# A change to a kernel

A Trainium2 kernel in raw Bass. Each change is traced through the code before it is run; then its result is given, and at the end why.

## The kernel

This version passes the check below. Parts that the changes do not touch are left out, as marked.

~~~python
from contextlib import ExitStack
import concourse.bass as bass
from concourse import mybir
F32 = mybir.dt.float32
U8 = mybir.dt.uint8
BF16 = mybir.dt.bfloat16
F16 = mybir.dt.float16
I32 = mybir.dt.int32
U32 = mybir.dt.uint32
ALU = mybir.AluOpType
ACT = mybir.ActivationFunctionType
P = 128
# ... lines 13 to 15 left out
TOP_K_EXPERTS = 8
MASKED = -1e35
FLOOR = -1e30
REMOVED = -3e38
N_BANKS = 8
BANK = 512
SLOTS = 96
# ... lines 23 to 32 stand in the diff
    C = ctx_in.shape[2]
    NT = B * S // P
    HB = S // P
    NE0, _, GU = gate_up.shape
    I0 = GU // 2
    KC = D // P
    IC = I0 // P
    T = B * S
    NE, I1, _ = w_down.shape
    HALF = T // 2
    TE = HALF // NE0
    TOPK = max(1, int(S * TOP_K_RATIO))
    ROUNDS = -(-TOPK // 8)
    SIM_SCALE = 1.0 / (float(C // HEADS0) ** 0.5 * HEADS0)
    SCORE_SCALE = float(C) ** -0.5
# ... lines 48 to 60 stand in the diff
        def sem(name):
            return stack.enter_context(nc.semaphore(name))
        ident = sb("ident", [P, P])
        xs = sb("xs", [P, NT, D])
        ctx_rows = sb("ctx_rows", [P, NT, C])
        ctx_t = sb("ctx_t", [C, T])
# ... lines 67 to 69 left out
        proj_rows = sb("proj_t", [P, 4, T])
        proj_t = proj_rows[0:C]
        sim = sb("sim", [P, NT, S])
        work = sb("work", [P, NT, S])
        top8 = sb("top8", [P, NT, ROUNDS, 8])
        adj = sb("adj", [P, NT, S])
# ... lines 76 to 95 left out
        base = sb("base", [P, NT, D])
        xn = sb("xn", [P, NT, D])
        xn_t = sb("xn_t", [P, KC, T])
# ... lines 99 to 110 left out
        router = sb("router", [P, KC, NE])
        logits = sb("logits", [P, NT, NE])
        logits_left = sb("logits_left", [P, NT, NE])
        l_top = sb("l_top", [P, NT, TOP_K_EXPERTS])
        l_neg = sb("l_neg", [P, NT])
# ... lines 116 to 137 stand in the diff
        over_end = sb("over_end", [P, NE])
        list_scratch = sb("list_scratch", [P, 3, NE])
        row_id = sb("row_id", [P, 1])
        slot_row = sb("slot_row", [P, SUBS])
        expert_id = sb("expert_id", [P, NE])
        over_of = sb("over_of", [P, 4])
# ... lines 144 to 169 stand in the diff
        bank_filled = sem("bank_filled")
        evac = {who: sem(who + "_evac") for who in ("act", "dve")}
        tanh_ready = sem("tanh_ready")
        coef_ready = sem("coef_ready")
        dve_step = sem("dve_step")
        pen_step, pen_ready = sem("pen_step"), sem("pen_ready")
        sig_ready, adj_ready = sem("sig_ready"), sem("adj_ready")
        base_ready = sem("base_ready")
        var_ready, rstd_ready, shift_ready = sem("var_ready"), sem("rstd_ready"), sem("shift_ready")
        top8_ready, rest_ready = sem("top8_ready"), sem("rest_ready")
        ab_ready = sem("ab_ready")
        xn_ready = sem("xn_ready")
        h0_ready = sem("h0_ready")
        ebias_ready, exp_ready, dead_ready = sem("ebias_ready"), sem("exp_ready"), sem("dead_ready")
        l_neg_ready, e_ready, rw_ready = sem("l_neg_ready"), sem("e_ready"), sem("rw_ready")
        consts_ready, rows_ready, rows_cleared = sem("consts_ready"), sem("rows_ready"), sem("rows_cleared")
        x3_ready, x_rows_ready = sem("x3_ready"), sem("x_rows_ready")
        chosen_ready, place_ready, over_diag_ready, over_ready = sem("chosen_ready"), sem("place_ready"), sem("over_diag_ready"), sem("over_ready")
        placed = [sem(f"placed{b}") for b in range(B)]
        x_landed = [sem(f"x_landed{n}") for n in range(X_RING)]
        w_landed = [sem(f"w_landed{n}") for n in range(W_RING)]
        scattered = [sem(f"scattered{n}") for n in range(Y_RING)]
        xt_filled, xt_copied, gu_filled = sem("xt_filled"), sem("xt_copied"), sem("gu_filled")
# ... lines 193 to 200 stand in the diff
            fills.append((name, engine))
            return len(fills) - 1
        F_CTX, F_PROJ, F_SIM, F_SCORE = {}, {}, {}, {}
# ... lines 204 to 206 left out
        F_SIM[0], F_SIM[1] = add_fill("sim", "dve"), add_fill("sim", "act")
        F_CTX[1] = add_fill("ctx", "act")
        F_PROJ[0, 1], F_PROJ[1, 1] = add_fill("q0", "act"), add_fill("k0", "act")
        F_SIM[2], F_SIM[3] = add_fill("sim", "act"), add_fill("sim", "act")
# ... lines 211 to 253 left out
        F_OVER = add_fill("over", "dve")
# ... lines 255 to 258 left out
        def bank(i):
            return psum[:, i % N_BANKS, :]
# ... lines 261 to 263 left out
        def tiles_of(b):
            return range(0, NT) if b is None else range(b * HB, (b + 1) * HB)
# ... lines 266 to 274 left out
        def need(eng, semaphore, n):
            if not (isinstance(n, int) and n <= 0):
                eng.wait_ge(semaphore, n)
# ... lines 278 to 282 left out
        SCATTERED = [16 * SUBS * len(range(n, UNITS, Y_RING)) for n in range(Y_RING)]
        block = stack.enter_context(nc.Block())
        @block.sync
        def _(sp):
# ... lines 287 to 292 left out
            sp.dma_start(gates[:, 0:2], g_xattn.rearrange("(a n) -> a n", a=1).to_broadcast([P, 2])).then_inc(ld["gates"], 16)
            sp.dma_start(gates[:, 2:4], g_ffn.rearrange("(a n) -> a n", a=1).to_broadcast([P, 2])).then_inc(ld["gates"], 16)
            sp.dma_start(gates[:, 4:5], gamma_raw.to_broadcast([P, 1])).then_inc(ld["gates"], 16)
            sp.dma_start(mask_s8[:], mask_ss.rearrange("(h p) m -> p h m", p=P)).then_inc(ld["ms"], 16)
            sp.dma_start(mask_b8[:].rearrange("p b s -> p (b s)"), mask_bs.rearrange("(a b) s -> a (b s)", a=1).to_broadcast([P, B * S])).then_inc(ld["mb"], 16)
            for e in range(NE0):
                sp.dma_start(gu_w[:, e], gate_up[e].rearrange("(k p) n -> p k n", p=P)).then_inc(ld["gu"], 16)
# ... lines 300 to 309 stand in the diff
                sp.dma_start(wgu[:, n].rearrange("p k n -> p (k n)"), w_gate_up[(e + 1) % NE]).then_inc(w_landed[n], 16)
                sp.dma_start(wd[:, n], w_down[(e + 1) % NE]).then_inc(w_landed[n], 16)
            def load_rows(e):
                n = e % X_RING
                need(sp, xt_copied, e - X_RING + 1)
                sp.dma_start(x_slots[n][0:SLOTS].rearrange("p i d -> p (i d)"),
                             by_expert[e + 1, 0:CAP * ROW].rearrange("(p n) -> p n", p=SLOTS)).then_inc(x_landed[n], 16)
            emptied(sp, F_SCORE[B - 1])
            for e in range(W_RING):
                load_weights(e)
            total_over = load_over(sp)
            for b in range(B):
                sp.wait_ge(placed[b], 16 * HB * TOP_K_EXPERTS)
            for e in range(X_RING):
                load_rows(e)
            for e in range(UNITS):
                if e + W_RING <= UNITS:
                    load_weights(e + W_RING)
                if e + X_RING < UNITS:
                    load_rows(e + X_RING)
            with sp.Fori(0, total_over) as j:
                first = sp.value_load(over_first[0:1, bass.ds(j, 1)], min_val=0, max_val=NE * T)
                e = load_over_expert(sp, j + 1)
                sp.wait_ge(xt_copied, j + UNITS)
                sp.dma_start(x_slots[LAST_X][0:SLOTS].rearrange("p i d -> p (i d)"),
                             rows_dram[bass.ds(first, CAP)].rearrange("(p i) d -> p (i d)", p=SLOTS)).then_inc(over_x, 16)
                sp.wait_ge(y_filled, j + (UNITS + 1))
# ... lines 337 to 350 stand in the diff
            sp.wait_ge(stored, 16 * NT)
            sp.wait_ge(w_landed[LAST_W], total_over * 32 + LAST_W_LANDED)
            sp.sem_inc(over_begun, 1)
        @block.gpsimd
        def _(pool):
            pool.memset(ident[:], 0.0).then_inc(ident_zero, 1)
            pool.wait_ge(ident_zero, 1)
# ... lines 358 to 364 stand in the diff
            pool.memset(ones_f[:], 1.0).then_inc(consts_ready, 1)
            pool.iota(row_id[:], [[0, 1]], base=0, channel_multiplier=1, allow_small_or_imprecise_dtypes=True).then_inc(consts_ready, 1)
# ... lines 367 to 374 stand in the diff
            pool.tensor_scalar(pen_s[:], mask_s8[:], MASKED, None, ALU.mult).then_inc(pen_step, 1)
            pool.wait_ge(ld["mb"], 16)
            pool.tensor_scalar(pen_b[:], mask_b8[:], MASKED, None, ALU.mult).then_inc(pen_step, 1)
            pool.wait_ge(pen_step, 3)
            for b in range(B):
                for h in range(HB):
                    pool.tensor_tensor(pen[:, b * HB + h], pen_s[:, h], pen_b[:, b], ALU.add).then_inc(pen_ready, 1)
            def inverse_deviation(n, b):
                tiles, count = span(b), layernorm_count(n, b)
                pool.wait_ge(var_ready, count)
                pool.tensor_tensor(rstd[:, n, tiles], var_eps[:, n, tiles], minus_half[:, tiles], ALU.pow).then_inc(rstd_ready, 1)
                pool.wait_ge(rstd_ready, count)
                pool.tensor_tensor(shift[:, n, tiles], neg_mean[:, n, tiles], rstd[:, n, tiles], ALU.mult).then_inc(shift_ready, 1)
            def up_times_silu(half, experts):
                for e in experts:
# ... lines 390 to 393 left out
                    pool.tensor_tensor(h0_t[:, q % 2].rearrange("p i t -> p (i t)"), silu0[:, q % 2], up0[:, q % 2],
                                       ALU.mult).then_inc(h0_ready, 1)
# ... lines 396 to 398 left out
            pool.tensor_scalar(a_scale[:], rstd[:, 0], coef[:, 2:3], 1.0, ALU.mult, ALU.add).then_inc(ab_ready, 1)
            pool.tensor_scalar(a_shift[:], shift[:, 0], coef[:, 2:3], None, ALU.mult).then_inc(ab_ready, 1)
# ... lines 401 to 410 left out
            def place_rows(b, picked_from, picked_to):
                for n in range(picked_from, picked_to):
                    h, k = n // TOP_K_EXPERTS, n % TOP_K_EXPERTS
                    t = b * HB + h
# ... lines 415 to 420 stand in the diff
            PICKS = HB * TOP_K_EXPERTS
            place_rows(0, 0, 2)
            inverse_deviation(2, 2)
# ... lines 424 to 427 left out
            place_rows(0, 10, 13)
            inverse_deviation(3, 3)
            place_rows(0, 13, PICKS)
# ... lines 431 to 442 stand in the diff
                pool.wait_ge(y_ready, j + (UNITS + 1))
# ... lines 444 to 451 stand in the diff
                if i >= N_BANKS:
                    emptied(pe, i - N_BANKS)
            pe.wait_ge(ident_ready, 1)
            def transpose_ctx(half):
                begin(F_CTX[half])
                for t in range(NT // 2):
                    last = pe.transpose(bank(F_CTX[half])[0:C, t * P:(t + 1) * P], ctx_rows[:, half * (NT // 2) + t, :], ident[:])
                last.then_inc(bank_filled, 1)
            def project(w, half):
                i = F_PROJ[w, half]
                begin(i)
                pe.matmul(bank(i)[0:C, :], w_t[:, w, :], ctx_t[:, half * HALF:(half + 1) * HALF], start=True, stop=True).then_inc(bank_filled, 1)
# ... lines 464 to 496 left out
            def transpose_adj(b):
                i = F_ADJT[b]
                begin(i)
                pe.wait_ge(adj_ready, HB * (b + 1))
# ... lines 501 to 505 left out
            def transpose_normed(fill, rows, ready, b):
                i = fill[b]
                begin(i)
                pe.wait_ge(ready, HB * (b + 1))
# ... lines 510 to 523 left out
            def expert_gate_up0(q):
                half, e = q // NE0, q % NE0
# ... lines 526 to 585 left out
            def rank_rows(b):
# ... lines 587 to 589 left out
                for h in range(HB):
                    t = b * HB + h
                    at = bank(i)[:, h * NE:(h + 1) * NE]
                    for n in range(t):
# ... lines 594 to 600 stand in the diff
            transpose_y0(3)
            transpose_normed(F_XNT2, x_rows, x_rows_ready, 2)
            router_logits(2)
            transpose_normed(F_XNT2, x_rows, x_rows_ready, 3)
# ... lines 605 to 608 left out
            for t in range(NT):
                last = pe.matmul(bank(F_COUNT)[:, 0:NE], ones_b[:], chosen[:, t, :], start=t == 0, stop=t == NT - 1)
# ... lines 611 to 613 left out
            pe.matmul(bank(F_OVER)[:, 0:3 * P], ones_f[:], over_diag[:].rearrange("p n j -> p (n j)"), start=True, stop=True).then_inc(bank_filled, 1)
            emptied(pe, F_OVER)
            emptied(pe, F_LOGIT[B - 1])
            total_over = load_over(pe)
            def transpose_slots(e):
                n = e % X_RING
                pe.wait_ge(x_landed[n], 16 * (e // X_RING + 1))
# ... lines 621 to 653 left out
            with pe.Fori(0, total_over) as j:
                pe.wait_ge(over_x, j * 16 + 16)
                pe.wait_ge(xt_copied, j + UNITS)
                pe.sem_inc(over_begun, 1)
# ... lines 658 to 665 left out
                pe.sem_inc(over_begun, 1)
                for part in range(2):
                    for k in range(KC):
                        last = pe.matmul(psum[0:I1, 2 + LAST_TWO, part * CAP:(part + 1) * CAP], wgu[:, LAST_W, k, part * I1:(part + 1) * I1],
                                         x_slots_t[:, LAST_TWO, k, :], start=k == 0, stop=k == KC - 1)
                last.then_inc(gu_filled, 1)
                pe.wait_ge(h_ready, j + (UNITS + 1))
                pe.wait_ge(y_ready, j + UNITS)
                pe.sem_inc(over_begun, 1)
                for i in range(SUBS):
                    last = pe.matmul(psum[0:SLOTS, 4 + LAST_TWO, i * D:(i + 1) * D], h1_t[:, LAST_TWO, i * SLOTS:(i + 1) * SLOTS], wd[:, LAST_W, :],
                                     start=True, stop=True)
# ... lines 678 to 690 stand in the diff
                act.wait_ge(bank_filled, i + 1)
            def copy_ctx(half):
                filled(F_CTX[half])
                act.copy(ctx_t[:, half * HALF:(half + 1) * HALF], bank(F_CTX[half])[0:C, :]).then_inc(evac["act"], 1)
            def copy_projection(w, half):
                i = F_PROJ[w, half]
                filled(i)
                dst = proj_t[:, w, half * HALF:(half + 1) * HALF]
                if w < 2:
                    act.copy(dst, bank(i)[0:C, :]).then_inc(evac["act"], 1)
                else:
                    act.activation(dst, bank(i)[0:C, :], ACT.Identity, bias=bias1[:, w - 2:w - 1]).then_inc(evac["act"], 1)
            def copy_scaled(dst, fill, b, scale):
                filled(fill[b])
                act.mul(dst[:, span(b)].rearrange("p h s -> p (h s)"), bank(fill[b]), scale).then_inc(evac["act"], 1)
# ... lines 706 to 716 left out
            for b in range(B):
                emptied(act, F_SIM[b])
                act.activation(adj[:, span(b)], sim[:, span(b)], ACT.Sigmoid).then_inc(sig_ready, 1)
# ... lines 720 to 726 left out
            for t in range(NT):
                act.activation(base[:, t], xs[:, t], ACT.Identity, bias=a_shift[:, t:t + 1], scale=a_scale[:, t:t + 1]).then_inc(base_ready, 1)
            def normalise(n, b):
                act.wait_ge(shift_ready, layernorm_count(n, b))
                for t in tiles_of(b):
                    dst, ready = (x_rows[:, t, 0:D], x_rows_ready) if n == 3 else (xn[:, t], xn_ready)
                    act.activation(dst, xs[:, t], ACT.Identity, bias=shift[:, n, t:t + 1], scale=rstd[:, n, t:t + 1]).then_inc(ready, 1)
# ... lines 734 to 738 left out
            def evacuate_down(q):
                filled(F_DOWN[q])
                half, e = q // NE0, q % NE0
# ... lines 742 to 745 left out
            def silu_and_up0(q):
# ... lines 747 to 749 left out
                act.activation(silu0[:, q % 2], bank(F_GATE[q])[:, 0:IC * TE], ACT.Silu).then_inc(evac["act"], 1)
                filled(F_UP[q])
                act.copy(up0[:, q % 2], bank(F_UP[q])[:, 0:IC * TE]).then_inc(evac["act"], 1)
            def exp_scores(b):
                for t in tiles_of(b):
                    act.wait_ge(ebias_ready, t + 1)
                    act.activation(work[:, t], work[:, t], ACT.Exp, bias=exp_bias[:, t:t + 1], scale=rstd[:, 2, t:t + 1],
                                   accum_out=row_sum[:, t:t + 1]).then_inc(exp_ready, 1)
            def copy_logits(b):
                filled(F_LOGIT[b])
                act.copy(logits[:, span(b)].rearrange("p h n -> p (h n)"), bank(F_LOGIT[b])[:, 0:HB * NE]).then_inc(evac["act"], 1)
            def exp_logits(b):
                act.wait_ge(l_neg_ready, b + 1)
                for t in tiles_of(b):
                    act.activation(e_val[:, t], logits[:, t], ACT.Exp, bias=l_neg[:, t:t + 1]).then_inc(e_ready, 1)
# ... lines 765 to 783 left out
            act.preload_act_table(ACT.Silu)
# ... lines 785 to 788 left out
            silu_and_up0(NE0 + 2)
            evacuate_down(NE0 + 1)
            normalise(3, 1)
# ... lines 792 to 804 stand in the diff
            finish_x3(1)
            normalise(3, 2)
            evacuate_xnt(F_XNT2, False, 2)
# ... lines 808 to 811 left out
            exp_logits(2)
            copy_logits(3)
            exp_logits(3)
            finish_x3(3)
            act.preload_act_table(ACT.Silu)
            total_over = load_over(act)
            def silu_gate(e):
                act.wait_ge(gu_filled, e + 1)
                need(act, h_ready, e - 1)
                act.activation(silu1[:, e % 2], psum[0:I1, 2 + e % 2, 0:CAP], ACT.Silu).then_inc(silu1_ready, 1)
            def copy_y(e):
# ... lines 823 to 829 stand in the diff
                    copy_y(e - 1)
            copy_y(UNITS - 1)
            with act.Fori(0, total_over) as j:
                act.wait_ge(gu_filled, j + (UNITS + 1))
                act.wait_ge(h_ready, j + UNITS)
# ... lines 835 to 841 stand in the diff
            def link(ins):
                steps[0] += 1
                ins.then_inc(dve_step, 1)
                dve.wait_ge(dve_step, steps[0])
            def filled(i):
                dve.wait_ge(bank_filled, i + 1)
            def statistics(n, b):
                tiles, both = tiles_of(b), span(b)
                for t in tiles:
                    last = dve.bn_stats(stats[:, t], xs[:, t])
                link(last)
# ... lines 853 to 856 left out
                dve.tensor_scalar(var_eps[:, n, both], mv[:, n, both, 1], EPS, None, ALU.add).then_inc(var_ready, 1)
            filled(F_W)
            dve.tensor_copy(w_t[:].rearrange("p w c -> p (w c)"), bank(F_W)[0:C, 0:4 * C]).then_inc(evac["dve"], 1)
            filled(F_PROJ[1, 0])
            dve.tensor_copy(proj_t[:, 1, 0:HALF], bank(F_PROJ[1, 0])[0:C, :]).then_inc(evac["dve"], 1)
            filled(F_SIM[0])
            dve.tensor_scalar(sim[:, 0:HB, :].rearrange("p h s -> p (h s)"), bank(F_SIM[0]), SIM_SCALE, None,
                              ALU.mult).then_inc(evac["dve"], 1)
            def keep_top(b):
                emptied(dve, F_SIM[b])
                tiles = range(b * HB, (b + 1) * HB)
                for r in range(ROUNDS):
                    for t in tiles:
                        if r:
                            dve.wait_ge(rest_ready, t % HB + 1 + HB * ((ROUNDS - 1) * b + r - 1))
                        dve.max(top8[:, t, r], (work if r else sim)[:, t]).then_inc(top8_ready, 1)
                    if r < ROUNDS - 1:
                        for t in tiles:
                            dve.wait_ge(top8_ready, t % HB + 1 + HB * (ROUNDS * b + r))
                            dve.match_replace(work[:, t], top8[:, t, r], (work if r else sim)[:, t], REMOVED).then_inc(rest_ready, 1)
                dve.wait_ge(top8_ready, HB * ROUNDS * (b + 1))
                dve.wait_ge(sig_ready, b + 1)
                for t in tiles:
                    kth = top8[:, t, (TOPK - 1) // 8, (TOPK - 1) % 8:(TOPK - 1) % 8 + 1]
                    dve.scalar_tensor_tensor(out=adj[:, t], in0=sim[:, t], scalar=kth, in1=adj[:, t], op0=ALU.is_ge,
                                             op1=ALU.mult).then_inc(adj_ready, 1)
# ... lines 883 to 889 left out
            def mix_adjacencies(b):
                two = span(b)
                filled(F_ADJT[b])
                dve.tensor_tensor(adj[:, two].rearrange("p h s -> p (h s)"), adj[:, two].rearrange("p h s -> p (h s)"),
                                  bank(F_ADJT[b]), ALU.add).then_inc(evac["dve"], 1)
                emptied(dve, F_ADJT[b])
                dve.wait_ge(base_ready, HB * (b + 1))
                link(dve.scalar_tensor_tensor(out=xs[:, two], in0=adj[:, two], scalar=coef[:, 1:2], in1=base[:, two],
                                              op0=ALU.mult, op1=ALU.add))
            def add_layer0(b):
                filled(F_YT[b])
                dve.scalar_tensor_tensor(out=xs[:, span(b)].rearrange("p h s -> p (h s)"), in0=bank(F_YT[b]),
                                         scalar=tg[:, 2:3], in1=xs[:, span(b)].rearrange("p h s -> p (h s)"),
                                         op0=ALU.mult, op1=ALU.add).then_inc(evac["dve"], 1)
                emptied(dve, F_YT[b])
            def masked_scores(b):
                tiles = tiles_of(b)
# ... lines 907 to 915 left out
                for t in tiles:
                    dve.scalar_tensor_tensor(out=exp_bias[:, t:t + 1], in0=row_max[:, t:t + 1], scalar=-1.0,
                                             in1=rstd[:, 2, t:t + 1], op0=ALU.mult, op1=ALU.mult).then_inc(ebias_ready, 1)
            def add_softmax(b):
                tiles, both = tiles_of(b), span(b)
# ... lines 921 to 923 left out
                dve.wait_ge(exp_ready, tiles.stop)
# ... lines 925 to 931 left out
                dve.sem_inc(dead_ready, 1)
            def choose_experts(b):
                tiles, both = tiles_of(b), span(b)
                emptied(dve, F_LOGIT[b])
                for t in tiles:
                    last = dve.max(l_top[:, t], logits[:, t])
                link(last)
                dve.tensor_scalar(l_neg[:, both], l_top[:, both, 0], -1.0, None, ALU.mult).then_inc(l_neg_ready, 1)
                for t in tiles:
                    last = dve.match_replace(logits_left[:, t], l_top[:, t], logits[:, t], REMOVED)
                link(last)
                dve.tensor_scalar(chosen[:, both], logits_left[:, both], REMOVED / 2, None, ALU.is_lt).then_inc(chosen_ready, 1)
# ... lines 944 to 955 stand in the diff
                emptied(dve, F_RANK[b])
                link(dve.tensor_tensor(place[:, both], place[:, both], chosen[:, both], ALU.mult))
                for t in tiles:
                    last = dve.max(place8[:, t], place[:, t])
                link(last)
                dve.tensor_scalar(place_at[:, both], place8[:, both], -1.0, None, ALU.add).then_inc(place_ready, 1)
            def router_weights(b):
                tiles, both = tiles_of(b), span(b)
                dve.wait_ge(e_ready, tiles.stop)
                dve.wait_ge(chosen_ready, b + 1)
                for t in tiles:
                    last = dve.scalar_tensor_tensor(out=e_val[:, t], in0=chosen[:, t], scalar=1.0, in1=e_val[:, t], op0=ALU.mult,
                                                    op1=ALU.mult, accum_out=e_sum[:, t:t + 1])
# ... lines 969 to 983 stand in the diff
                statistics(1, b)
            keep_top(2)
            mix_adjacencies(2)
# ... lines 987 to 994 left out
            emptied(dve, F_SCORE[B - 1])
            masked_scores(0)
            masked_scores(1)
            for b in (0, 1):
                add_softmax(b)
# ... lines 1000 to 1006 stand in the diff
                statistics(2, b)
            masked_scores(2)
            masked_scores(3)
            for b in (2, 3):
# ... lines 1011 to 1020 stand in the diff
            dve.tensor_scalar(n_over[:], bank(F_COUNT)[:, 0:NE], 1.0, -1.0, ALU.max, ALU.add).then_inc(evac["dve"], 1)
            emptied(dve, F_COUNT)
            link(dve.tensor_scalar(n_over_i[:, 0], n_over[:], 683.0, None, ALU.mult))
            link(dve.tensor_scalar(n_over_i[:, 1], n_over_i[:, 0], 17, None, ALU.arith_shift_right))
            link(dve.tensor_copy(n_over[:], n_over_i[:, 1]))
            link(dve.tensor_scalar(n_over[:, 0:1], n_over[:, 0:1], 1.0, None, ALU.add))
            link(dve.tensor_tensor_scan(over_end[:], n_over[:], zeros[:], 0.0, ALU.add, ALU.add))
            dve.tensor_copy(over_total[0:1, 0:1], over_end[0:1, NE - 1:NE])
            link(dve.tensor_scalar(list_scratch[:, 0], over_end[:], row_id[:], 0.0, ALU.is_le, ALU.add, accum_out=over_of[:, 0:1]))
            link(dve.scalar_tensor_tensor(out=list_scratch[:, 1], in0=over_end[:], scalar=row_id[:], in1=n_over[:],
                                          op0=ALU.is_le, op1=ALU.mult, accum_out=over_of[:, 1:2]))
            link(dve.tensor_scalar(over_of[:, 0:1], over_of[:, 0:1], float(NE - 1), None, ALU.min))
            link(dve.tensor_tensor(over_of[:, 1:2], row_id[:], over_of[:, 1:2], ALU.subtract))
            link(dve.tensor_scalar(over_of[:, 3:4], over_of[:, 0:1], 0.0, None, ALU.is_gt))
            link(dve.tensor_tensor(over_of[:, 1:2], over_of[:, 1:2], over_of[:, 3:4], ALU.add))
            link(dve.tensor_scalar(over_of[:, 1:2], over_of[:, 1:2], float(CAP), None, ALU.mult))
            link(dve.scalar_tensor_tensor(out=list_scratch[:, 2], in0=expert_id[:], scalar=over_of[:, 0:1], in1=counts[:],
                                          op0=ALU.is_equal, op1=ALU.mult, accum_out=over_of[:, 2:3]))
            link(dve.tensor_tensor(over_of[:, 2:3], over_of[:, 2:3], over_of[:, 1:2], ALU.subtract))
            link(dve.scalar_tensor_tensor(out=over_of[:, 1:2], in0=over_of[:, 0:1], scalar=float(T), in1=over_of[:, 1:2], op0=ALU.mult, op1=ALU.add))
            for n in range(3):
                last = dve.tensor_scalar(over_diag[:, n], ident[:], over_of[:, n:n + 1], None, ALU.mult)
            last.then_inc(over_diag_ready, 1)
            filled(F_OVER)
# ... lines 1045 to 1074 stand in the diff
                up_times_silu1(e)
                if e + 2 < UNITS:
                    copy_slots_t(e + 2)
            with dve.Fori(0, total_over) as j:
# ... lines 1079 to 1100 stand in the diff
def kernel(**inputs):
    import numpy as _np
    import concourse.bacc as _bacc
# ... lines 1104 to 1125 left out
~~~

## The check

Each version is built for the chip and then run in the instruction-level simulator with its race detector on. The run must end, and the outputs must be finite and agree with the reference within bounds. A version can fail by a data race, a semaphore race, a deadlock, NaN or inf, wrong values, a read of memory that it has not written, or a refusal by the build. The simulator fills memory that was never written with NaN and refuses most reads of bytes that still belong to an earlier tile. The race detector takes semaphore waits and drains, with what follows from them, as order. Queue order serves between TensorE's matmuls and transposes, except in the row-tile case below; on another engine it does not order a compute instruction's write after an earlier compute instruction's read, whatever the distance. It also counts as data races, when nothing orders them, two engines on one PSUM bank and 32-partition quadrant, reads included; two matmuls from different row tiles of one tiling mode into one bank and quadrant; and two Pool instructions in which different Q7 cores both read or both write the same 16 partitions, the cores being counted from each operand's start partition. A wait on an engine's compute instruction covers its earlier compute instructions. Most reads of SBUF or PSUM bytes last written under another tensor's name are refused, padding included.

## Change 1, to the kernel above

~~~diff
--- before.py
+++ after.py
@@ -23,10 +23,9 @@
 SUBS = 2
 CAP = SLOTS * SUBS
 W_RING = 8
-X_RING = 10
+X_RING = 9
 Y_RING = 4
 T_RING = 8
-K_RING = 4
 def gated_layers_kernel(nc, x, ctx_in, mask_ss, mask_bs, g_xattn, g_ffn, wq0, wk0, gamma_raw, gate_up, down,
                         wq1, bq1, wk1, bk1, router_w, w_gate_up, w_down, out):
     B, S, D = x.shape
@@ -48,13 +47,14 @@
     x_f = x.rearrange("b s d -> (b s) d").rearrange("(t p) d -> p t d", p=P)
     out_f = out.rearrange("b s d -> (b s) d").rearrange("(t p) d -> p t d", p=P)
     ctx_f = ctx_in.rearrange("b s d -> (b s) d").rearrange("(t p) d -> p t d", p=P)
-    ROW = D + NE
+    ROW = D + 1 + NE
     UNITS = NE - 1
     LAST_W_LANDED = 32 * (UNITS // W_RING + 1)
     LAST_W, LAST_X, LAST_Y, LAST_T, LAST_TWO = UNITS % W_RING, UNITS % X_RING, UNITS % Y_RING, UNITS % T_RING, UNITS % 2
     MAX_OVER = P // 2
+    CLEAR_P = P // 2
     rows_dram = nc.dram_tensor("expert_rows", [NE * T + CAP, ROW], F32, kind="Internal").ap()
-    picks_dram = nc.dram_tensor("token_picks", [T * TOP_K_EXPERTS, D], F32, kind="Internal").ap()
+    sums_dram = [nc.dram_tensor(f"token_sums{n}", [T + CAP, D], F32, kind="Internal").ap() for n in range(Y_RING)]
     with ExitStack() as stack:
         def sb(name, shape, dt=F32):
             return stack.enter_context(nc.sbuf_tensor(name, shape, dt))
@@ -116,22 +116,17 @@
         e_val = sb("e_val", [P, NT, NE])
         e_sum = sb("e_sum", [P, NT])
         e_scale = sb("e_scale", [P, NT])
-        rw = sb("rw", [P, NT, NE])
         zeros = sb("zeros", [P, NE])
         chosen = sb("chosen", [P, NT, NE], BF16)
         before = sb("before", [P, P], BF16)
         ones_b = sb("ones_b", [P, P], BF16)
         ones_f = sb("ones_f", [P, P])
-        order = sb("order", [P, NT, NE])
-        token_end = sb("token_end", [P, NT])
         first_row = sb("first_row", [P, NE])
         place = sb("place", [P, NT, NE])
         place8 = sb("place8", [P, NT, TOP_K_EXPERTS])
         place_at = sb("place_at", [P, NT, TOP_K_EXPERTS], U32)
         x_rows = sb("x_rows", [P, NT, ROW])
         empty_rows = sb("empty_rows", [P, SUBS, ROW])
-        pick_w = sb("pick_w", [P, NT, TOP_K_EXPERTS])
-        picked = xn[:].rearrange("p t d -> p (t d)").rearrange("p (t k n) -> p t k n", t=4, k=TOP_K_EXPERTS)
         counts = sb("counts", [P, NE])
         n_over = sb("n_over", [P, NE])
         n_over_i = sb("n_over_i", [P, 2, NE], I32)
@@ -144,26 +139,28 @@
         over_diag = sb("over_diag", [P, 3, P])
         over_void = sb("over_void", [P, SUBS, P])
         over_target = sb("over_target", [P, SUBS], U32)
+        over_w = sb("over_w", [P, SUBS])
+        spare_row = sb("spare_row", [P, SUBS])
         over_expert = sb("over_expert", [1, P], I32)
         over_first = sb("over_first", [1, P], I32)
         over_total = sb("over_total", [1, 4], I32)
         reuse = gu_w[:].rearrange("p e k n -> p (e k n)")
-        cuts = [0, 4 * SUBS * ROW]
+        cuts = [0, 3 * SUBS * ROW]
         for n in (2 * KC * CAP, 2 * CAP, 2 * CAP):
             cuts.append(cuts[-1] + n)
-        x_homes = [(reuse, n) for n in range(4)]
+        x_homes = [(reuse, n) for n in range(3)]
         for home in (sim, work):
             x_homes += [(home[:].rearrange("p t s -> p (t s)"), n) for n in range(3)]
         x_slots = [home[:, n * SUBS * ROW:(n + 1) * SUBS * ROW].rearrange("p (i d) -> p i d", i=SUBS) for home, n in x_homes]
         target = sb("target", [P, T_RING, SUBS], U32)
+        slot_w = sb("slot_w", [P, T_RING, SUBS])
         x_slots_t = reuse[:, cuts[1]:cuts[2]].rearrange("p (n k c) -> p n k c", n=2, k=KC)
         silu1 = reuse[0:I1, cuts[2]:cuts[3]].rearrange("p (n c) -> p n c", n=2)
         h1_t = reuse[0:I1, cuts[3]:cuts[4]].rearrange("p (n c) -> p n c", n=2)
         wgu = sb("wgu", [P, W_RING, KC, 2 * I1])
         wd = proj_rows[0:I1].rearrange("p w t -> p (w t)")[:, 0:W_RING * D].rearrange("p (n d) -> p n d", n=W_RING)
         y_slots = down_w[:].rearrange("p e i d -> p (e i d)").rearrange("p (n i d) -> p n i d", n=Y_RING, i=SUBS)
-        diag = xn_t[:].rearrange("p k t -> p (k t)").rearrange("p (n k j) -> p n k j", n=2, k=TOP_K_EXPERTS)
-        picks = [t[:].rearrange("p t s -> p (t s)") for t in (sim, work, adj, base)]
+        sums = [t[:].rearrange("p t s -> p (t s)").rearrange("p (t d) -> p t d", d=D) for t in (sim, work, adj, base)]
         psum = stack.enter_context(nc.psum_tensor("psum", [P, N_BANKS, BANK], F32))
         ld = {n: sem("ld_" + n) for n in ("x", "ctx", "w", "bias", "gates", "ms", "mb", "gu", "down", "router")}
         ident_zero, ident_ready = sem("ident_zero"), sem("ident_ready")
@@ -193,8 +190,9 @@
         silu1_ready, h_ready, y_filled, y_ready = sem("silu1_ready"), sem("h_ready"), sem("y_filled"), sem("y_ready")
         over_x, over_target_ready = sem("over_x"), sem("over_target_ready")
         over_begun = sem("over_begun")
-        picks_landed = [sem(f"picks_landed{n}") for n in range(K_RING)]
-        diag_ready, picks_summed = sem("diag_ready"), sem("picks_summed")
+        sums_cleared = sem("sums_cleared")
+        sums_landed = [[sem(f"sums_landed{half}_{n}") for n in range(Y_RING)] for half in range(2)]
+        tokens_summed = sem("tokens_summed")
         out_ready, stored = sem("out_ready"), sem("stored")
         fills = []
         def add_fill(name, engine):
@@ -300,10 +298,13 @@
             for e in range(NE0):
                 sp.dma_start(down_w[:, e], down[e].rearrange("(k p) n -> p k n", p=P)).then_inc(ld["down"], 16)
             sp.dma_start(router[:], router_w.rearrange("(k p) n -> p k n", p=P)).then_inc(ld["router"], 16)
-            sp.wait_ge(rows_ready, 2)
+            sp.wait_ge(rows_ready, 3)
             by_expert = rows_dram[0:NE * T].rearrange("(e r) d -> e (r d)", e=NE)
             sp.dma_start(by_expert[:, 0:CAP * ROW].rearrange("e (p n) -> p e n", p=SLOTS),
                          empty_rows[0:SLOTS].rearrange("p (a i) d -> p a (i d)", a=1).to_broadcast([SLOTS, NE, SUBS * ROW])).then_inc(rows_cleared, 16)
+            for n in range(Y_RING):
+                sp.dma_start(sums_dram[n].rearrange("(r p) d -> p r d", p=CLEAR_P),
+                             empty_rows[0:CLEAR_P, 0:1, 0:D].to_broadcast([CLEAR_P, (T + CAP) // CLEAR_P, D])).then_inc(sums_cleared, 16)
             def load_weights(e):
                 n = e % W_RING
                 need(sp, y_filled, e - W_RING + 1)
@@ -337,14 +338,14 @@
                 sp.dma_start(wgu[:, LAST_W].rearrange("p k n -> p (k n)"), w_gate_up[bass.ds(e, 1)].rearrange("a p n -> p (a n)")).then_inc(w_landed[LAST_W], 16)
                 sp.dma_start(wd[:, LAST_W], w_down[bass.ds(e, 1)].rearrange("a p n -> p (a n)")).then_inc(w_landed[LAST_W], 16)
             for n in range(Y_RING):
-                if n != LAST_Y:
+                if n == LAST_Y:
+                    sp.wait_ge(scattered[n], total_over * (16 * SUBS) + SCATTERED[n])
+                    sp.sem_inc(over_begun, 1)
+                else:
                     sp.wait_ge(scattered[n], SCATTERED[n])
-            sp.wait_ge(scattered[LAST_Y], total_over * (16 * SUBS) + SCATTERED[LAST_Y])
-            sp.sem_inc(over_begun, 1)
-            picks_f = picks_dram.rearrange("(t p k) d -> t p (k d)", p=P, k=TOP_K_EXPERTS)
-            for t in range(NT):
-                need(sp, picks_summed, t - K_RING + 1)
-                sp.dma_start(picks[t % K_RING], picks_f[t]).then_inc(picks_landed[t % K_RING], 16)
+                for half in range(2):
+                    tiles = slice(half * NT // 2, (half + 1) * NT // 2)
+                    sp.dma_start(sums[n][:, tiles], sums_dram[n][0:T].rearrange("(t p) d -> p t d", p=P)[:, tiles]).then_inc(sums_landed[half][n], 16)
             for t in range(NT):
                 sp.wait_ge(out_ready, t + 1)
                 sp.dma_start(out_f[:, t], xs[:, t]).then_inc(stored, 16)
@@ -358,7 +359,8 @@
             pool.affine_select(out=ident[:], in_=ident[:], compare_op=ALU.not_equal, fill=1.0, base=0,
                                pattern=[[-1, P]], channel_multiplier=1).then_inc(ident_ready, 1)
             pool.memset(empty_rows[:, :, 0:D], 0.0).then_inc(rows_ready, 1)
-            pool.memset(empty_rows[:, :, D:ROW], 1.0).then_inc(rows_ready, 1)
+            pool.memset(empty_rows[:, :, D + 1:ROW], 0.0).then_inc(rows_ready, 1)
+            pool.iota(empty_rows[:, :, D].bitcast(U32), [[1, SUBS]], base=T, channel_multiplier=SUBS).then_inc(rows_ready, 1)
             pool.memset(minus_half[:], -0.5).then_inc(pen_step, 1)
             pool.memset(zeros[:], 0.0).then_inc(consts_ready, 1)
             pool.memset(ones_b[:], 1.0).then_inc(consts_ready, 1)
@@ -367,8 +369,9 @@
             pool.iota(slot_row[:], [[1, SUBS]], base=0, channel_multiplier=SUBS, allow_small_or_imprecise_dtypes=True).then_inc(consts_ready, 1)
             pool.iota(expert_id[:], [[1, NE]], base=0, channel_multiplier=0, allow_small_or_imprecise_dtypes=True).then_inc(consts_ready, 1)
             pool.iota(first_row[:], [[T, NE]], base=1, channel_multiplier=0, allow_small_or_imprecise_dtypes=True).then_inc(consts_ready, 1)
-            pool.iota(token_end[:], [[P * TOP_K_EXPERTS, NT]], base=TOP_K_EXPERTS, channel_multiplier=TOP_K_EXPERTS, allow_small_or_imprecise_dtypes=True).then_inc(consts_ready, 1)
-            pool.wait_ge(consts_ready, 8)
+            pool.iota(spare_row[:], [[1, SUBS]], base=T, channel_multiplier=SUBS, allow_small_or_imprecise_dtypes=True).then_inc(consts_ready, 1)
+            pool.iota(x_rows[:, :, D].bitcast(U32), [[P, NT]], base=0, channel_multiplier=1).then_inc(consts_ready, 1)
+            pool.wait_ge(consts_ready, 9)
             pool.affine_select(out=before[:], in_=ones_b[:], compare_op=ALU.is_gt, fill=0.0, base=0,
                                pattern=[[1, P]], channel_multiplier=-1).then_inc(consts_ready, 1)
             pool.wait_ge(ld["ms"], 16)
@@ -415,6 +418,7 @@
                     if n == 0:
                         pool.wait_ge(rows_cleared, 16)
                         pool.wait_ge(place_ready, b + 1)
+                        pool.wait_ge(rw_ready, b + 1)
                         pool.wait_ge(x_rows_ready, HB * (b + 1))
                     pool.indirect_dma_start(rows_dram, bass.IndirectOffsetOnAxis(ap=place_at[:, t, k:k + 1], axis=0),
                                             x_rows[:, t, :], None).then_inc(placed[b], 16)
@@ -431,12 +435,13 @@
             for b in range(1, B):
                 place_rows(b, 0, PICKS)
             total_over = load_over(pool)
+            pool.wait_ge(sums_cleared, 16 * Y_RING)
             def scatter(e):
                 n = e % Y_RING
                 pool.wait_ge(y_ready, e + 1)
                 for i in range(SUBS):
-                    pool.indirect_dma_start(picks_dram, bass.IndirectOffsetOnAxis(ap=target[0:SLOTS, e % T_RING, i:i + 1], axis=0),
-                                            y_slots[0:SLOTS, n, i, :], None, bounds_check=T * TOP_K_EXPERTS - 1, oob_is_err=False).then_inc(scattered[n], 16)
+                    pool.indirect_dma_start(sums_dram[n], bass.IndirectOffsetOnAxis(ap=target[0:SLOTS, e % T_RING, i:i + 1], axis=0),
+                                            y_slots[0:SLOTS, n, i, :], None, bounds_check=T + CAP - 1, oob_is_err=True, compute_op=ALU.add).then_inc(scattered[n], 16)
             for e in range(UNITS):
                 scatter(e)
             with pool.Fori(0, total_over) as j:
@@ -444,8 +449,8 @@
                 pool.wait_ge(over_target_ready, j + 1)
                 pool.sem_inc(over_begun, 1)
                 for i in range(SUBS):
-                    pool.indirect_dma_start(picks_dram, bass.IndirectOffsetOnAxis(ap=over_target[0:SLOTS, i:i + 1], axis=0),
-                                            y_slots[0:SLOTS, LAST_Y, i, :], None, bounds_check=T * TOP_K_EXPERTS - 1, oob_is_err=False).then_inc(scattered[LAST_Y], 16)
+                    pool.indirect_dma_start(sums_dram[LAST_Y], bass.IndirectOffsetOnAxis(ap=over_target[0:SLOTS, i:i + 1], axis=0),
+                                            y_slots[0:SLOTS, LAST_Y, i, :], None, bounds_check=T + CAP - 1, oob_is_err=True, compute_op=ALU.add).then_inc(scattered[LAST_Y], 16)
         @block.tensor
         def _(pe):
             def begin(i):
@@ -594,7 +599,7 @@
                         pe.matmul(at, ones_b[:], chosen[:, n, :], start=n == 0, stop=False)
                     last = pe.matmul(at, before[:], chosen[:, t, :], start=t == 0, stop=True)
                 last.then_inc(bank_filled, 1)
-            pe.wait_ge(consts_ready, 9)
+            pe.wait_ge(consts_ready, 10)
             rank_rows(0)
             rank_rows(1)
             transpose_y0(2)
@@ -678,13 +683,13 @@
                 last.then_inc(y_filled, 1)
             pe.wait_ge(y_ready, total_over + UNITS)
             pe.sem_inc(over_begun, 1)
-            for t in range(NT):
-                pe.wait_ge(diag_ready, t + 1)
-                pe.wait_ge(picks_landed[t % K_RING], 16 * (t // K_RING + 1))
-                for k in range(TOP_K_EXPERTS):
-                    last = pe.matmul(psum[:, t, 0:D], diag[:, t % 2, k, :], picks[t % K_RING][:, k * D:(k + 1) * D],
-                                     start=k == 0, stop=k == TOP_K_EXPERTS - 1)
-                last.then_inc(picks_summed, 1)
+            for half in range(2):
+                for n in range(Y_RING):
+                    pe.wait_ge(sums_landed[half][n], 16)
+                for t in range(half * NT // 2, (half + 1) * NT // 2):
+                    for n in range(Y_RING):
+                        last = pe.matmul(psum[:, t, 0:D], ident[:], sums[n][:, t], start=n == 0, stop=n == Y_RING - 1)
+                    last.then_inc(tokens_summed, 1)
         @block.scalar
         def _(act):
             def filled(i):
@@ -792,13 +797,13 @@
             evacuate_xnt(F_XNT2, False, 0)
             evacuate_xnt(F_XNT2, False, 1)
             silu_and_up0(2 * NE0 - 1)
+            act.preload_act_table(ACT.Exp)
             copy_logits(0)
             copy_logits(1)
+            exp_logits(0)
+            exp_logits(1)
             evacuate_down(2 * NE0 - 2)
             evacuate_down(2 * NE0 - 1)
-            act.preload_act_table(ACT.Exp)
-            exp_logits(0)
-            exp_logits(1)
             exp_scores(2)
             exp_scores(3)
             finish_x3(0)
@@ -823,7 +828,10 @@
                 n = e % Y_RING
                 act.wait_ge(y_filled, e + 1)
                 need(act, scattered[n], 16 * SUBS * (e // Y_RING))
-                act.copy(y_slots[0:SLOTS, n].rearrange("p i d -> p (i d)"), psum[0:SLOTS, 4 + e % 2, 0:SUBS * D]).then_inc(y_ready, 1)
+                for i in range(SUBS):
+                    last = act.activation(y_slots[0:SLOTS, n, i], psum[0:SLOTS, 4 + e % 2, i * D:(i + 1) * D], ACT.Copy,
+                                          scale=slot_w[0:SLOTS, e % T_RING, i:i + 1])
+                last.then_inc(y_ready, 1)
             for e in range(UNITS):
                 silu_gate(e)
                 if e:
@@ -835,7 +843,10 @@
                 act.activation(silu1[:, LAST_TWO], psum[0:I1, 2 + LAST_TWO, 0:CAP], ACT.Silu).then_inc(silu1_ready, 1)
                 act.wait_ge(y_filled, j + (UNITS + 1))
                 act.wait_ge(scattered[LAST_Y], j * (16 * SUBS) + SCATTERED[LAST_Y])
-                act.copy(y_slots[0:SLOTS, LAST_Y].rearrange("p i d -> p (i d)"), psum[0:SLOTS, 4 + LAST_TWO, 0:SUBS * D]).then_inc(y_ready, 1)
+                for i in range(SUBS):
+                    last = act.activation(y_slots[0:SLOTS, LAST_Y, i], psum[0:SLOTS, 4 + LAST_TWO, i * D:(i + 1) * D], ACT.Copy,
+                                          scale=over_w[0:SLOTS, i:i + 1])
+                last.then_inc(y_ready, 1)
         @block.vector
         def _(dve):
             steps = [0]
@@ -944,12 +955,7 @@
             def place_rows(b):
                 tiles, both = tiles_of(b), span(b)
                 dve.wait_ge(chosen_ready, b + 1)
-                dve.wait_ge(consts_ready, 9)
-                for t in tiles:
-                    last = dve.tensor_tensor_scan(order[:, t], chosen[:, t], zeros[:], 0.0, ALU.add, ALU.add)
-                link(last)
-                for t in tiles:
-                    dve.tensor_scalar(x_rows[:, t, D:ROW].bitcast(U32), order[:, t], -1.0, token_end[:, t:t + 1], ALU.mult, ALU.add)
+                dve.wait_ge(consts_ready, 10)
                 filled(F_RANK[b])
                 dve.tensor_tensor(place[:, both], bank(F_RANK[b])[:, 0:HB * NE].rearrange("p (h e) -> p h e", h=HB),
                                   first_row[:].rearrange("p (a e) -> p a e", a=1).to_broadcast([P, HB, NE]), ALU.add).then_inc(evac["dve"], 1)
@@ -969,15 +975,8 @@
                 link(last)
                 link(dve.reciprocal(e_scale[:, both], e_sum[:, both]))
                 link(dve.tensor_scalar(e_scale[:, both], e_scale[:, both], tg[:, 3:4], None, ALU.mult))
-                dve.tensor_tensor(rw[:, both], e_val[:, both], e_scale[:, both].rearrange("p (t a) -> p t a", a=1).to_broadcast([P, HB, NE]),
+                dve.tensor_tensor(x_rows[:, both, D + 1:ROW], e_val[:, both], e_scale[:, both].rearrange("p (t a) -> p t a", a=1).to_broadcast([P, HB, NE]),
                                   ALU.mult).then_inc(rw_ready, 1)
-            def pick_weights(b):
-                dve.wait_ge(rw_ready, b + 1)
-                for t in tiles_of(b):
-                    for k in range(TOP_K_EXPERTS):
-                        last = dve.scalar_tensor_tensor(out=picked[:, t % 4, k], in0=order[:, t], scalar=float(TOP_K_EXPERTS - k), in1=rw[:, t],
-                                                        op0=ALU.is_equal, op1=ALU.mult, accum_out=pick_w[:, t, k:k + 1])
-                link(last)
             keep_top(1)
             for b in (0, 1):
                 mix_adjacencies(b)
@@ -1000,7 +999,9 @@
                 statistics(3, b)
             choose_experts(0)
             choose_experts(1)
+            router_weights(0)
             place_rows(0)
+            router_weights(1)
             place_rows(1)
             for b in (2, 3):
                 add_layer0(b)
@@ -1011,10 +1012,10 @@
                 add_softmax(b)
                 statistics(3, b)
             choose_experts(2)
-            router_weights(0)
+            choose_experts(3)
+            router_weights(2)
             place_rows(2)
-            choose_experts(3)
-            router_weights(1)
+            router_weights(3)
             place_rows(3)
             filled(F_COUNT)
             dve.tensor_copy(counts[:], bank(F_COUNT)[:, 0:NE])
@@ -1045,30 +1046,22 @@
             dve.tensor_copy(over_expert[:], bank(F_OVER)[0:1, 0:P])
             dve.tensor_copy(over_first[:], bank(F_OVER)[0:1, P:2 * P])
             for i in range(SUBS):
-                last = dve.tensor_scalar(over_void[:, i], bank(F_OVER)[:, 2 * P:3 * P], slot_row[:, i:i + 1], float(1 << 20), ALU.is_le, ALU.mult)
+                last = dve.tensor_scalar(over_void[:, i], bank(F_OVER)[:, 2 * P:3 * P], slot_row[:, i:i + 1], spare_row[:, i:i + 1], ALU.is_le, ALU.mult)
             last.then_inc(evac["dve"], 1)
             emptied(dve, F_OVER)
             dve.sem_inc(over_ready, 1)
-            router_weights(2)
-            router_weights(3)
-            for b in range(B):
-                pick_weights(b)
             total_over = load_over(dve)
             def copy_slots_t(e):
                 dve.wait_ge(xt_filled, e + 1)
                 need(dve, gu_filled, e - 1)
                 need(dve, scattered[e % Y_RING], 16 * SUBS * ((e - T_RING) // Y_RING + 1))
-                dve.tensor_copy(target[0:SLOTS, e % T_RING], x_slots[e % X_RING][0:SLOTS, :, D + e + 1].bitcast(U32))
+                dve.tensor_copy(target[0:SLOTS, e % T_RING], x_slots[e % X_RING][0:SLOTS, :, D].bitcast(U32))
+                dve.tensor_copy(slot_w[0:SLOTS, e % T_RING], x_slots[e % X_RING][0:SLOTS, :, D + e + 2])
                 dve.tensor_copy(x_slots_t[:, e % 2].rearrange("p k n -> p (k n)"), psum[:, e % 2, 0:KC * CAP]).then_inc(xt_copied, 1)
             def up_times_silu1(e):
                 dve.wait_ge(silu1_ready, e + 1)
                 need(dve, y_filled, e - 1)
                 dve.tensor_tensor(h1_t[:, e % 2], silu1[:, e % 2], psum[0:I1, 2 + e % 2, CAP:2 * CAP], ALU.mult).then_inc(h_ready, 1)
-            def build_diag(t):
-                need(dve, picks_summed, t - 1)
-                for k in range(TOP_K_EXPERTS):
-                    last = dve.tensor_scalar(diag[:, t % 2, k, :], ident[:], pick_w[:, t, k:k + 1], None, ALU.mult)
-                last.then_inc(diag_ready, 1)
             copy_slots_t(0)
             copy_slots_t(1)
             for e in range(UNITS):
@@ -1079,22 +1072,22 @@
                 e = load_over_expert(dve, j)
                 dve.wait_ge(over_x, j * 16 + 16)
                 dve.wait_ge(scattered[LAST_Y], j * (16 * SUBS) + SCATTERED[LAST_Y])
-                dve.tensor_tensor(over_target[0:SLOTS], x_slots[LAST_X][0:SLOTS, :, bass.ds(e + D, 1)].rearrange("p i a -> p (i a)").bitcast(U32),
-                                  over_void[0:SLOTS, :, bass.ds(j, 1)].rearrange("p i a -> p (i a)"), ALU.max).then_inc(over_target_ready, 1)
+                dve.tensor_copy(over_w[0:SLOTS], x_slots[LAST_X][0:SLOTS, :, bass.ds(e + D + 1, 1)].rearrange("p i a -> p (i a)"))
+                for i in range(SUBS):
+                    last = dve.scalar_tensor_tensor(out=over_target[0:SLOTS, i:i + 1], in0=x_slots[LAST_X][0:SLOTS, i, D:D + 1].bitcast(U32),
+                                                    scalar=spare_row[0:SLOTS, i:i + 1], in1=over_void[0:SLOTS, i, bass.ds(j, 1)],
+                                                    op0=ALU.min, op1=ALU.max)
+                last.then_inc(over_target_ready, 1)
                 dve.wait_ge(xt_filled, j + (UNITS + 1))
                 dve.wait_ge(gu_filled, j + UNITS)
                 dve.tensor_copy(x_slots_t[:, LAST_TWO].rearrange("p k n -> p (k n)"), psum[:, LAST_TWO, 0:KC * CAP]).then_inc(xt_copied, 1)
                 dve.wait_ge(silu1_ready, j + (UNITS + 1))
                 dve.wait_ge(y_filled, j + UNITS)
                 dve.tensor_tensor(h1_t[:, LAST_TWO], silu1[:, LAST_TWO], psum[0:I1, 2 + LAST_TWO, CAP:2 * CAP], ALU.mult).then_inc(h_ready, 1)
-            build_diag(0)
-            build_diag(1)
             dve.wait_ge(x3_ready, NT)
             for t in range(NT):
-                dve.wait_ge(picks_summed, t + 1)
+                dve.wait_ge(tokens_summed, t + 1)
                 dve.tensor_tensor(xs[:, t], psum[:, t, 0:D], x3[:, t], ALU.add).then_inc(out_ready, 1)
-                if t + 2 < NT:
-                    build_diag(t + 2)
 _INS = ["x", "ctx_512", "mask_SxS2_bk1", "mask_BxS2_bf0", "g_xattn", "g_ffn", "L0_xattn_Wq", "L0_xattn_Wk",
         "L0_xattn_gamma_raw", "L0_ffn_gate_up_proj", "L0_ffn_down_proj", "L1_xattn_Wq", "L1_xattn_bq", "L1_xattn_Wk",
         "L1_xattn_bk", "L1_ffn_gate_w"]
~~~

### Trace

**Step 1. Inventory, in diff order.**
- Constants: X_RING 10→9, K_RING gone, ROW = D+1+NE, CLEAR_P = 64, `picks_dram` → four `sums_dram` of T+CAP rows.
- SBUF: `rw`, `order`, `token_end`, `pick_w`, `picked`, `diag`, `picks` go. `over_w`, `spare_row`, `slot_w` and `sums` views on sim/work/adj/base come. `reuse` holds 3 row slots.
- Semaphores: `sums_cleared`, `sums_landed[2][4]`, `tokens_summed`.
- SP: rows_ready 3, clears of `sums_dram`, loads of sums per ring entry.
- Pool: index iotas, consts 9 then 10, `rw_ready` wait, accumulating scatters.
- PE: consts 10, identity matmuls summing four buffers.
- ACT: Exp work moved earlier, `copy_y` scaled by `slot_w` or `over_w`.
- DVE: router weights moved and written into `x_rows`, new target and weight copies, `build_diag` removed.

**Step 2. Sizes.** `bank(i)[0:C, :]` takes HALF columns, so T = 1024 and NT = 8. The sums view and the banks fit S = D = 256, HB = 2, B = 4. NE is not printed; CAP 192 and T·8 picks suggest 64, which is assumed. Then ROW = 321 and UNITS = 63. Three slots in `sim` take 3·2·321 = 1926 of 2048 floats. `reuse` slots take 1926 where 2560 stood before. LAST_X = 63%9 = 0 (in reuse), LAST_Y = 3. SBUF shrinks by `rw` and `order`. Net semaphores: +10 −6 −1, a small growth.

**Step 3. Constant counts.** Incrementers are zeros, ones_b, ones_f, row_id, slot_row, expert_id, first_row, spare_row and the x_rows iota: 9. `before` makes 10. Pool waits 9; PE and DVE wait 10. `rows_ready` has two memsets and one iota, matching 3.

**Step 4. Are all bytes of a placed row written?** Columns 0:D come from ACT under `x_rows_ready`. Column D is Pool's iota, token P·t+p, covered by `consts_ready` 9. Columns D+1:ROW come from `router_weights` under `pool.wait_ge(rw_ready, b + 1)`. No column is left.

**Step 5. Clearing.** `(T + CAP) // CLEAR_P` = 1216/64 = 19 exactly, so row r·64+p covers 1216 rows. Four DMAs give 64, and Pool waits `16 * Y_RING` = 64. The full count is required, so partial completions cannot satisfy it. Empty slot (p,i) carries T+2p+i, at most T+191, equal to the bound.

**Step 6. Do accumulating scatters overlap?** The Trainium skill's DMA page warns that an accumulate loses writes landing in between, and that duplicates within one DMA lose addends. Within a unit, an expert's tokens are distinct and its empty slots have distinct spare rows, so the i=0 and i=1 DMAs touch disjoint rows. Units 0 and 4 share `sums_dram[0]`: scatter(4) waits y_ready 5, while ACT's copy_y(4) first waits scattered[0] ≥ 32, all of unit 0. Unit 60 needs 32·15 = 480 likewise. In the over loop ACT waits `j * (16 * SUBS) + SCATTERED[LAST_Y]` before its copy. Pool's wait on `y_ready` thus orders each accumulate after the previous one. Different ring entries use different DRAM tensors.

**Step 7. Over targets.** Rows past CAP may hold garbage. A garbage index read as U32 is non-negative; `min` with spare_row bounds it, and over_void equals spare_row for a void slot, so `max` yields exactly spare_row. A valid slot has over_void 0 and index below T, so it keeps its index. A NaN product only reaches rows T and up, and SP reads `[0:T]`. Whether DRAM garbage occurs is unchanged from the old chunk load.

**Step 8. Weight columns.** Unit e serves expert e+1: D+1+(e+1) = D+e+2, as written. The over path uses e+D+1. slot_w[0] is rewritten at unit 8, where DVE waits scattered[0] ≥ 32·((8−8)//4+1) = 32; unit 0's scatter followed ACT's read. At e = 62 the wait is 32·(54//4+1) = 448 on scattered[2], covering unit 54. For the first read, ACT's y_filled depends on h_ready, and DVE increments that after the slot_w copy. `over_w` is guarded by the same scattered[LAST_Y] wait and read after y_filled. The scale is an SBUF [96,1] pointer, a form the ScalarE page allows.

**Step 9. Can early sum loads overwrite live row slots?** Units 57, 58, 59 last use sim; 60, 61, 62 last use work. sums[1] goes into work once scattered[1] covers unit 61. Is unit 62's slot already read? DVE runs copy_slots_t(62) after up_times_silu1(60) and before up_times_silu1(61). Hence y(61), which needs h(61), implies that copy and the transposes behind xt_filled 63. sums[0] follows unit 60; h(60) comes after copy_slots_t(61), past 57–59. Moreover SP has left its over loop, whose last trip waits y_filled past every unit, and total_over is at least 1 from `n_over[:, 0:1]` plus 1. That second wait also covers another NE. adj and base have no user in the printed expert loop.

**Step 10. Reordering and deadlock.** ACT now runs exp_logits(0), (1) before evacuate_down(2·NE0−2). They need l_neg_ready 2. ACT's earlier normalise(3,1) already proves DVE passed `statistics(3, 1)`, right before choose_experts(0). The two choose calls need only copy_logits(0), (1), issued before. router_weights(0) then needs e_ready 2, supplied without DVE's later work. For b = 2, 3, choose_experts(3) needs copy_logits(3), after exp_logits(2), which needs choose_experts(2), already done. Lines 605–608 and 808–811 are left out; nothing printed shows a fill of logits 3 waiting on rank 2 being emptied. Pool's rw_ready wait is met before place_ready, since DVE issues router_weights(b) before place_rows(b).

**Step 11. Final sum.** PE waits y_ready = total_over+63, so ACT and DVE readers of banks 0–5 are finished. Each `psum[:, t, 0:D]` has its own bank, start only at n = 0, four matmuls. Eight separate landed semaphores are each waited at 16. DVE reads bank t after tokens_summed t+1 while PE writes later banks. `x3_ready` wait remains. Removed waits on `picks_summed` protected only the diag and picks rings, which no longer exist.

**Step 12. Other operands.** over_void uses two fp32 pointer scalars with one PSUM input. The over_target inputs are [96,1], mixed U32 and fp32 as the old max operation had. Scatters with add are issued from Pool, the engine that supports accumulation. Pool's disjoint memsets and iotas start at partition 0, so cores match.

**Step 13. Weighing.** No fault follows from printed lines. The riskiest new access is the accumulate into a shared `sums_dram[n]`; ACT's `need(act, scattered[n], 16 * SUBS * (e // Y_RING))` before y_ready closes it. Remaining risk lies in the omitted fill order and in operand rules. The forecast is a pass.

Verdict before the run: it passes the check (chance of passing: 80 in 100).

### Result

The version passed the check. It also gave the right result on a Trainium2 chip.

## Why change 1 passed

A near version failed with a semaphore race:

~~~text
SemaphoreRace: PE (I-2778) waits for semaphore $182 sums_landed0 >= 16, which can be met by SP (I-453) (incremented it to 16) and also by SP (I-454) (incremented it to 32): on hardware the wait may pass after either.
~~~

From that version to this one:

~~~diff
--- before.py
+++ after.py
@@ -192,5 +192,5 @@
         over_begun = sem("over_begun")
         sums_cleared = sem("sums_cleared")
-        sums_landed = [sem(f"sums_landed{n}") for n in range(Y_RING)]
+        sums_landed = [[sem(f"sums_landed{half}_{n}") for n in range(Y_RING)] for half in range(2)]
         tokens_summed = sem("tokens_summed")
         out_ready, stored = sem("out_ready"), sem("stored")
@@ -346,5 +346,5 @@
                 for half in range(2):
                     tiles = slice(half * NT // 2, (half + 1) * NT // 2)
-                    sp.dma_start(sums[n][:, tiles], sums_dram[n][0:T].rearrange("(t p) d -> p t d", p=P)[:, tiles]).then_inc(sums_landed[n], 16)
+                    sp.dma_start(sums[n][:, tiles], sums_dram[n][0:T].rearrange("(t p) d -> p t d", p=P)[:, tiles]).then_inc(sums_landed[half][n], 16)
             for t in range(NT):
                 sp.wait_ge(out_ready, t + 1)
@@ -686,5 +686,5 @@
             for half in range(2):
                 for n in range(Y_RING):
-                    pe.wait_ge(sums_landed[n], 16 * (half + 1))
+                    pe.wait_ge(sums_landed[half][n], 16)
                 for t in range(half * NT // 2, (half + 1) * NT // 2):
                     for n in range(Y_RING):
@@ -798,11 +798,11 @@
             evacuate_xnt(F_XNT2, False, 1)
             silu_and_up0(2 * NE0 - 1)
+            act.preload_act_table(ACT.Exp)
             copy_logits(0)
             copy_logits(1)
+            exp_logits(0)
+            exp_logits(1)
             evacuate_down(2 * NE0 - 2)
             evacuate_down(2 * NE0 - 1)
-            act.preload_act_table(ACT.Exp)
-            exp_logits(0)
-            exp_logits(1)
             exp_scores(2)
             exp_scores(3)
~~~

The easiest place to break is the handover from SP's loads to PE's sums. For each `n`, SP issues two loads of `sums[n]`, one per half, with no wait between them. PE needs only the first half before tile 0.

In the near version both loads did `.then_inc(sums_landed[n], 16)`, and PE waited `16 * (half + 1)`. The message names that: PE (I-2778) waits for `sums_landed0 >= 16`, which SP (I-453) meets at 16 and SP (I-454) may also meet. The rule that fails the near version comes from the message. The Trainium skill's DMA page gives the chip's side: a semaphore collects up to 16 separate engine completions, so with two DMAs in flight on one semaphore, increments of the later can fill the count before the earlier has fully landed. PE could then multiply stale bytes of `sums[0]`; the near version on a chip is not run.

This version declares `sums_landed{half}_{n}`, increments `sums_landed[half][n]` and waits `pe.wait_ge(sums_landed[half][n], 16)`. Each of the eight semaphores gets one DMA, so 16 means that half has landed.

The accumulating scatters are ordered too: ACT's `need(act, scattered[n], 16 * SUBS * (e // Y_RING))` precedes `y_ready`, on which Pool waits before adding into the same `sums_dram[n]`.

The trace in hindsight. The forecast was right. The deciding fact stands in step 11, "Eight separate landed semaphores are each waited at 16", but without its reason: two loads of one `sums[n]` are in flight together. Step 13 called the accumulating scatter the riskiest access instead; steps 5 to 9 close that and the buffer reuse soundly.

Step 10 rested on left-out lines for the fill order, step 2 on an assumed NE of 64, and step 9 on printed lines alone for `adj` and `base`. The pass settles that the build accepts the operands and the order runs without deadlock; the chip result shows it also came out right there.

To carry over. When one load is split into several DMAs so that a consumer can start after the first part, check that each part in flight has its own semaphore, since an intermediate count on a shared one does not say which part landed.
